# A change to a kernel

A Trainium2 kernel in Tile. Each change is traced through the code before it is run; then its result is given, and at the end why.

## The inputs

The reference program's inputs, by name, type and shape:

~~~text
x: float32 [16, 128, 256]
ctx_2048: float32 [16, 128, 256]
mask_1x1x2048x2048_if1: int32 [1, 1, 256, 256]
L0_attn_w_q: float32 [256, 256]
L0_attn_w_k: float32 [256, 256]
L0_attn_w_v: float32 [256, 256]
L0_attn_w_o: float32 [256, 256]
L0_xattn_wq: float32 [128, 128]
L0_xattn_bq: float32 [128]
L0_xattn_wk: float32 [128, 128]
L0_xattn_bk: float32 [128]
L0_xattn_wv: float32 [128, 128]
L0_xattn_bv: float32 [128]
L0_xattn_wo: float32 [128, 128]
L0_xattn_bo: float32 [128]
L0_ffn_W1: float32 [8, 256, 512]
L0_ffn_b1: float32 [8, 512]
L0_ffn_W2: float32 [8, 512, 512]
L0_ffn_b2: float32 [8, 512]
L0_ffn_W3: float32 [8, 512, 256]
L0_ffn_b3: float32 [8, 256]
L0_ffn_Wg: float32 [256, 8]
L0_ffn_bg: float32 [8]
L1_attn_W_q: float32 [256, 256]
L1_attn_Wd_kv: float32 [64, 256]
L1_attn_W_uv: float32 [256, 64]
L1_attn_W_uk: float32 [256, 64]
L1_attn_W_o: float32 [256, 256]
L1_attn_gamma: float32 [64]
L1_attn_beta: float32 [64]
L1_ffn_W_q: float32 [256, 128]
L1_ffn_keys: float32 [2, 64, 64]
L1_ffn_down_embed: float32 [512, 256]
L1_ffn_up_embed: float32 [512, 256]
L1_ffn_gate_w: float32 [256, 1024]
L1_ffn_up_w: float32 [256, 1024]
L1_ffn_down_w: float32 [1024, 256]
~~~

## The kernel

This version passes the check below. Parts that the changes do not touch are left out, as marked.

~~~python
import math
from contextlib import ExitStack
import concourse.bass as bass
import concourse.tile as tile
from concourse import mybir
from concourse.masks import make_causal_mask, make_identity
from concourse._compat import with_exitstack
F32 = mybir.dt.float32
BF16 = mybir.dt.bfloat16
I32 = mybir.dt.int32
U32 = mybir.dt.uint32
AF = mybir.ActivationFunctionType
ALU = mybir.AluOpType
AX = mybir.AxisListType
PSUM = bass.MemoryType.PSUM
P = 128
D = 256
# ... lines 18 to 22 left out
CAP = 640
@with_exitstack
def kernel_body(ctx: ExitStack, tc: tile.TileContext, a: dict, out: bass.AP):
    nc = tc.nc
    B = a["x"].shape[0]
    NT = B * P
    HALF = NT // 2
    const = ctx.enter_context(tc.tile_pool(name="const", bufs=1))
    xpool = ctx.enter_context(tc.tile_pool(name="xpool", bufs=1))
    wp = ctx.enter_context(tc.tile_pool(name="weights", bufs=1))
    small = ctx.enter_context(tc.tile_pool(name="small", bufs=4))
    def load(pool, shape, src, name, dtype=F32, eng=None):
        t = pool.tile(shape, dtype, name=name)
        (eng or nc.sync).dma_start(t, src)
        return t
    x_t = []
    x_t.append(load(xpool, [P, D], a["x"][0], "x_0"))
    layer0 = ctx.enter_context(ExitStack())
    mw = layer0.enter_context(tc.tile_pool(name="moe_w", bufs=2, side="right"))
    w0 = layer0.enter_context(tc.tile_pool(name="w0", bufs=1, side="right"))
    attn = ctx.enter_context(ExitStack())
    cpool = attn.enter_context(tc.tile_pool(name="ctxpool", bufs=1))
    prep = ctx.enter_context(ExitStack())
    pw0 = prep.enter_context(tc.tile_pool(name="prep", bufs=1))
    w0f = load(pw0, [P, 4, 2, D], a["w0"].rearrange("(c p) w o -> p w c o", p=P), "w0f")
    for b in range(1, B):
# ... lines 49 to 79 stand in the diff
    nc.vector.tensor_copy(identb, ident)
    ones = const.tile([P, P], F32, name="ones")
    nc.gpsimd.memset(ones, 1.0)
    nhalf = const.tile([P, 1], F32, name="nhalf")
    nc.gpsimd.memset(nhalf, -0.5)
    causal = const.tile([P, P], F32, name="causal")
    make_causal_mask(nc, causal, mask_val=NEG)
    caus = const.tile([P, P], BF16, name="caus")
    nc.vector.tensor_copy(caus, causal)
    causT = const.tile([P, P], BF16, name="causT")
    ones16 = const.tile([P, 2, 32], F32, name="ones16")
    ones8 = const.tile([P, 4, 32], F32, name="ones8")
    for t, per in ((ones16, 2), (ones8, 4)):
        nc.gpsimd.memset(t, 0.0)
        for i in range(per):
            nc.gpsimd.memset(t[:, i, i * 32 // per : (i + 1) * 32 // per], 1.0)
    pick = const.tile([P, 4, P], BF16, name="pick")
    nc.vector.tensor_copy(pick, hm[:, 6:10].unsqueeze(2).to_broadcast([P, 4, P]))
    above = const.tile([P, P], BF16, name="above")
    nc.gpsimd.memset(above, 1.0)
    nc.gpsimd.affine_select(
        above, above, pattern=[[1, P]], compare_op=ALU.is_gt, fill=0.0, base=0, channel_multiplier=-1
    )
    onesb = const.tile([P, P], BF16, name="onesb")
    nc.gpsimd.memset(onesb, 1.0)
    iota8 = const.tile([P, 8], F32, name="iota8")
    nc.gpsimd.iota(iota8, [[1, 8]], base=0, channel_multiplier=0, allow_small_or_imprecise_dtypes=True)
    gv = const.tile([P, B, 8], F32, name="gv")
    oh = const.tile([P, B, 2, 8], F32, name="oh")
    place = const.tile([P, B, 2], U32, name="place")
    free = [const.tile([P, 8], F32, name=f"free_{n}") for n in range(2)]
    nc.gpsimd.memset(free[0], 0.0)
    xs = tc.dram_tile([8 * CAP + 8 * NT, D], F32, name="xs")
# ... lines 113 to 121 left out
    def normalised(dst, src):
        st = small.tile([P, 6], F32, name="st")
# ... lines 124 to 128 left out
        nc.vector.tensor_scalar(dst, src, mv[:, 0:1], rstd, ALU.subtract, ALU.mult)
    evacuations = [0]
    def evacuate(dst, src):
        evacuations[0] += 1
        if evacuations[0] % 2:
            nc.vector.tensor_copy(dst, src)
        else:
            nc.scalar.copy(dst, src)
    def mm(*args, **kw):
        tc.keep_in_program_order(nc.tensor.matmul(*args, **kw))
    def turned(out, src, identity):
        tc.keep_in_program_order(nc.tensor.transpose(out, src, identity))
    def score_pools(st, pairs, singles, ahead=4):
        return dict(
            st=st.enter_context(tc.tile_pool(name="ps_st", bufs=pairs, space=PSUM)),
            o=st.enter_context(tc.tile_pool(name="ps_o", bufs=1, space=PSUM)),
            m=st.enter_context(tc.tile_pool(name="ps_m", bufs=singles, space=PSUM)),
            w=st.enter_context(tc.tile_pool(name="att_w", bufs=2)),
            q=st.enter_context(tc.tile_pool(name="att_q", bufs=ahead)),
            v=st.enter_context(tc.tile_pool(name="att_v", bufs=1)),
            p=st.enter_context(tc.tile_pool(name="att_p", bufs=5)),
        )
    def by_beats(H, lag, score, jobs):
        ends = [n for n, _ in jobs]
        for n in range(min(ends), (B - 1) * H + max(ends) + 1):
            s, t, v = (divmod(n - d, H) if 0 <= n - d < B * H else None for d in (0, lag, lag + 2))
            score["beat"](s, t)
            if v:
                score["sums"](*v)
            for at, job in jobs:
                b, rest = divmod(n - at, H)
                if rest == 0 and 0 <= b < B:
                    job(b)
    def head_columns(pool, keys, heads, name):
        hd = 32 * 4 * (2 if keys == 1 else 1) // heads
        per = 32 // hd
        tiles = []
        for n in range(4):
            t = pool.tile([P, heads // per * keys, per * (32 + hd)], F32, name=f"{name}_{n}")
            nc.gpsimd.memset(t, 0.0)
            tiles.append(t)
# ... lines 170 to 172 left out
    def max_columns(pool, name):
        tiles = []
        for n in range(2):
            t = pool.tile([P, 2, P], BF16, name=f"{name}_{n}")
            nc.gpsimd.memset(t, 0.0)
            tiles.append(t)
        return tiles
    def turned_maxima(pl, nm, parts, per):
        at = parts.rearrange("p c (g n) -> p c g n", g=4)
        rest = nm
        for t in range(3):
            part = at[:, :, :, 4 * t : 4 * t + per]
            nc.vector.tensor_copy(part, rest)
            if t < 2:
                left = pl["w"].tile([P, 2, 4, per], F32, name=f"left{t}")
                nc.vector.tensor_tensor(left, rest, part, ALU.subtract)
                rest = left
        pt = pl["m"].tile([P, 2, P], BF16, name="ps_m")
        for c in range(2):
            turned(pt[:, c, :], parts[:, c, :], identb)
        nmT = pl["w"].tile([P, 2, P], BF16, name="nmT")
        nc.scalar.copy(nmT, pt)
        return nmT
    def divided(pl, o):
        r = pl["w"].tile([P, D], F32, name="r")
        nc.scalar.activation(r, o[:, 1, :], AF.Ln)
        nc.scalar.activation(r, r, AF.Exp, scale=-1.0)
        oT = pl["w"].tile([P, 2, P], F32, name="oT")
        nc.vector.tensor_tensor(oT.rearrange("p c q -> p (c q)"), o[:, 0, :], r, ALU.mult)
        return oT
    def rows_of(g):
        return slice(32 * g, 32 * g + 32)
    def causal_scores(pl, kept, scale=1.0):
        def beat(s, t):
            if t:
                zt, gt = kept[t[0]], 2 * t[1]
                pt = pl["st"].tile([P, 2, 2, 2, P], F32, name="ps_st")
# ... lines 210 to 213 left out
                ps = pl["st"].tile([P, 2, 2, 2, P], F32, name="ps_st")
            for on, dst, mask in ((t, t and pt, causT), (s, s and ps, caus)):
                if on:
                    for g in range(2):
                        mm(
                            dst[:, g].rearrange("p c i t -> p (c i) t"), lhsT=identb,
                            rhs=mask.unsqueeze(1).to_broadcast([P, 4, P]), start=True, stop=False,
                        )
            if t:
                for i in range(2):
                    for g in range(2):
                        mm(
# ... lines 226 to 228 left out
            for c in range(2):
                if t:
                    for g in range(2):
                        mm(
# ... lines 233 to 235 left out
                if s:
                    for i in range(2):
                        for g in range(2):
                            mm(
# ... lines 240 to 242 left out
            if s:
                nc.vector.tensor_reduce(
                    zs["nm"].rearrange("p c g n -> p g c n")[:, gs : gs + 2], ps, AX.X, ALU.max, negate=True
                )
            if t:
                pT = pl["p"].tile([P, 2, 2, 2, P], F32, name="pT")
                nc.scalar.activation(pT, pt, AF.Exp, scale=scale)
                zt.setdefault("pT", []).append(pT)
        def sums(b, i):
            z = kept[b]
            if i == 0:
                z["o"] = pl["o"].tile([P, 2, D], F32, name="ps_o")
            o = z["o"]
            for c in range(2):
                for g in range(4):
                    mm(
# ... lines 259 to 261 left out
            for g in range(4):
                mm(
# ... lines 264 to 266 left out
        return dict(beat=beat, sums=sums)
    def cross_scores(pl, heads, kept):
        per = heads // 4
# ... lines 270 to 274 left out
                pt = pl["st"].tile([P, 2, 2, D], F32, name="ps_st")
# ... lines 276 to 280 left out
                ps = pl["st"].tile([P, 2, 2, D], F32, name="ps_st")
# ... lines 282 to 308 left out
        def sums(b, u):
# ... lines 310 to 315 left out
            first, last = u == 0, u == heads // 2 - 1
# ... lines 317 to 330 left out
            t=st.enter_context(tc.tile_pool(name="ps_t", bufs=2, space=PSUM)),
            o=st.enter_context(tc.tile_pool(name="ps_o", bufs=1, space=PSUM)),
# ... lines 333 to 338 left out
        ps = pl["m"].tile([P, 2, P], F32, name="ps_m")
# ... lines 340 to 343 left out
        tiles = []
# ... lines 345 to 360 left out
    def cross_heads(pl, heads, q, k, v, masked=None):
        hd = P // heads
        per = 32 // hd
# ... lines 364 to 366 left out
        first = True
        for j in range(per):
            for g in range(4):
                h = g * per + j
                rows = slice(32 * g, 32 * g + 32)
                ps = pl["s"].tile([P, 2, D], F32, name="ps_s")
                pr = pl["p"].tile([P, 2, D], F32, name="pr")
# ... lines 374 to 389 left out
                for qc in range(2):
                    nc.scalar.activation(
                        pr[:, qc, :], src[:, qc, :], AF.Exp, bias=nm[:, qc, h : h + 1], scale=sign,
                        accum_out=l[:, qc, h : h + 1],
# ... lines 394 to 399 left out
                for kc in range(2):
# ... lines 401 to 404 left out
                    first = False
# ... lines 406 to 442 left out
    ps = pprep.tile([P, 4], F32, name="ps_prep")
    nc.tensor.matmul(ps, lhsT=ones, rhs=asum, start=True, stop=True)
# ... lines 445 to 464 left out
    bias = w0.tile([P, 2, D], F32, name="bias")
# ... lines 466 to 487 left out
    with ExitStack() as st:
# ... lines 489 to 503 left out
        def turned_integers(qb, tag):
# ... lines 505 to 507 left out
            qT = pl["w"].tile([P, 2, P], BF16, name=f"qT_{tag}")
# ... lines 509 to 513 left out
        def step(b):
# ... lines 515 to 522 left out
            sv = small.tile([P, 1], F32, name="sv")
            nc.vector.tensor_mul(sv, isx, wmean[:, 2:3])
            kept[b] = xqT, row, sv
        def project(b):
            xqT, row, sv = kept[b]
# ... lines 528 to 562 left out
        def finish(b):
            oqT, so = kept.pop(b)
            po = pl["m"].tile([P, D], F32, name="ps_m")
            for c in range(2):
                mm(po, lhsT=oqT[:, c, :], rhs=wout[:, c, :], start=(c == 0), stop=(c == 1))
            xn = pl["w"].tile([P, D], F32, name="xn")
            nc.vector.scalar_tensor_tensor(xn, po, so, x_t[b], ALU.mult, ALU.add)
            normalised(x_t[b], xn)
# ... lines 571 to 583 left out
    def gate_turn(pl, b):
# ... lines 585 to 587 left out
        xT = pl["w"].tile([P, 2, P], F32, name="gate_xT")
        nc.scalar.copy(xT, pt)
        gates[b] = xT
    def gate(pl, b):
        xT = gates[b]
        pg = pl["m"].tile([P, 8], F32, name="ps_m")
# ... lines 594 to 598 left out
        nc.vector.tensor_reduce(gm, gw, AX.X, ALU.max, negate=True)
        gs = small.tile([P, 1], F32, name="gs")
        nc.scalar.activation(gw, gw, AF.Exp, bias=gm, accum_out=gs)
# ... lines 602 to 611 left out
        both = small.tile([P, 8], BF16, name="both")
        nc.vector.tensor_tensor(both, oh[:, b, 0, :], oh[:, b, 1, :], ALU.add)
        gates[b] = gf, both
    def places(pl, b):
        gf, both = gates.pop(b)
# ... lines 617 to 619 left out
        at = small.tile([P, 8], F32, name="at")
# ... lines 621 to 624 left out
        pf = small.tile([P, 2], F32, name="place_f")
        nc.vector.tensor_reduce(pf, own_at, AX.X, ALU.add)
        past = small.tile([P, 2], F32, name="past")
        nc.vector.tensor_scalar(past, gf, float(NT - CAP), float(8 * CAP), ALU.mult, ALU.add)
        nc.vector.scalar_tensor_tensor(past, pf, float(CAP), past, ALU.is_ge, ALU.mult)
        nc.vector.scalar_tensor_tensor(pf, gf, float(CAP), pf, ALU.mult, ALU.add)
        nc.vector.tensor_tensor(place[:, b, :], pf, past, ALU.add)
        for n in range(2):
            nc.gpsimd.indirect_dma_start(
                out=xs[:, :], out_offset=bass.IndirectOffsetOnAxis(ap=place[:, b, n : n + 1], axis=0), in_=x_t[b],
                in_offset=None,
            )
    def cross_finish(pl, b, oT):
        po = pl["m"].tile([P, D], F32, name="ps_m")
        mm(po, lhsT=xw[:, 5, :], rhs=oT.rearrange("p c q -> p (c q)"), start=True, stop=True)
        xn = pl["w"].tile([P, D], F32, name="xn")
        nc.vector.scalar_tensor_tensor(xn, po, xb[:, 4:5], x_t[b], ALU.add, ALU.add)
        normalised(x_t[b], xn)
    def rope_cross_plain(st):
# ... lines 644 to 647 left out
        def side(b, n, src):
            pab = pl["m"].tile([P, 2, D], F32, name="ps_m")
            for i in range(2):
                mm(pab[:, i, :], lhsT=xw[:, 2 * n + i, :], rhs=src, start=True, stop=True)
            return rotated(pl, pab, n, "wq"[n])
        def queries(b):
            q = side(b, 0, x_t[b])
# ... lines 655 to 660 left out
        def values(b):
            pv = pl["m"].tile([P, 2, P], F32, name="ps_m")
            for kc in range(2):
                mm(pv[:, kc, :], lhsT=ctx_t[b][:, kc * P : (kc + 1) * P], rhs=xw[:, 4, :], start=True, stop=True)
            v = kept[b]["v"] = v8[b % 4]
            nc.vector.tensor_tensor(
                own_columns(v, 8), pv.rearrange("p c (g i d) -> p (c g) i d", g=4, i=4),
                bv2.rearrange("p (g i d) -> p g i d", g=8, i=4), ALU.add,
# ... lines 669 to 673 left out
        def finish(b):
            cross_finish(pl, b, kept.pop(b))
        by_beats(
            8, 10, cross_scores(pl, 16, kept),
            [(19, divide), (9, maxima), (-6, queries), (-5, keys), (4, values), (21, finish),
             (22, lambda b: gate_turn(pl, b)), (23, lambda b: gate(pl, b)), (24, lambda b: places(pl, b))],
        )
    def rope_cross_masked(st):
        pl = attention_pools(st)
        v8 = padded(pl["v"], 16, "v8")
        for b in range(B):
            rot = []
            for n, src in ((0, x_t[b]), (1, ctx_t[b])):
                pab = pl["m"].tile([P, 2, D], F32, name="ps_m")
                nc.tensor.matmul(pab[:, 0, :], lhsT=xw[:, 2 * n, :], rhs=src, start=True, stop=True)
                nc.tensor.matmul(pab[:, 1, :], lhsT=xw[:, 2 * n + 1, :], rhs=src, start=True, stop=True)
                rot.append(rotated(pl, pab, n, "w"))
# ... lines 691 to 694 left out
            for kc in range(2):
                nc.tensor.matmul(
                    pv[:, kc, :], lhsT=ctx_t[b][:, kc * P : (kc + 1) * P], rhs=xw[:, 4, :], start=True, stop=True
                )
            vn = pl["w"].tile([P, 2, P], F32, name="v")
            nc.vector.tensor_tensor(vn, pv, bv2.rearrange("p (c d) -> p c d", c=2), ALU.add)
# ... lines 701 to 706 left out
    taken_out = nc.values_load(n_out[0:1, 0:1], min_val=0, max_val=D * D)
    with tc.If(taken_out == 0) as cmp:
        with ExitStack() as st:
            rope_cross_plain(st)
    with cmp.Else():
        with ExitStack() as st:
            rope_cross_masked(st)
    def experts_by_place():
        with ExitStack() as st:
            hp = st.enter_context(tc.tile_pool(name="moe_h", bufs=2))
            ps_h = st.enter_context(tc.tile_pool(name="ps_h", bufs=2, space=PSUM))
            ps_x = st.enter_context(tc.tile_pool(name="ps_x", bufs=2, space=PSUM))
            ps_e = st.enter_context(tc.tile_pool(name="ps_e", bufs=2, space=PSUM))
            C = CAP // P
            H = CAP // 2
            for e in range(8):
                w1, w2, w3 = load_expert(e)
                xe = hp.tile([P, C, D], F32, name="xe")
                nc.sync.dma_start(xe, xs[e * CAP : (e + 1) * CAP, :].rearrange("(c p) d -> p c d", p=P))
                xT = hp.tile([P, 2, CAP], F32, name="xeT")
                for c0 in range(0, C, 2):
                    n = min(2, C - c0)
                    ps = ps_x.tile([P, 2, 2, P], F32, name="ps_x")
                    for c in range(n):
                        for h in range(2):
                            nc.tensor.transpose(ps[:, h, c, :], xe[:, c0 + c, h * P : (h + 1) * P], ident)
                    nc.vector.tensor_copy(
                        xT[:, :, c0 * P : (c0 + n) * P].rearrange("p h (c t) -> p h c t", c=n), ps[:, :, 0:n, :]
                    )
                h1 = hp.tile([P, 4, CAP], F32, name="h1")
                h2 = hp.tile([P, 4, CAP], F32, name="h2")
                for w, src, dst, parts, layer in ((w1, xT, h1, 2, 0), (w2, h1, h2, 4, 1)):
                    for hc in range(4):
                        ps = ps_h.tile([P, 2, 512], F32, name="ps_h")
# ... lines 741 to 746 left out
                        nc.scalar.activation(
                            dst[:, hc, :].rearrange("p (n t) -> p n t", n=2), ps[:, :, 0:H], AF.Gelu,
                            bias=b12[:, layer, e, hc : hc + 1],
                        )
                ye = hp.tile([P, C, D], F32, name="ye")
# ... lines 752 to 759 left out
    def experts_on_all():
        with ExitStack() as st:
            sp = st.enter_context(tc.tile_pool(name="moe_s", bufs=1))
            hp = st.enter_context(tc.tile_pool(name="moe_h", bufs=2))
            ps_h = st.enter_context(tc.tile_pool(name="ps_h", bufs=4, space=PSUM))
            ps_e = st.enter_context(tc.tile_pool(name="ps_e", bufs=3, space=PSUM))
            xT = sp.tile([P, 2, NT], F32, name="xT")
            for b in range(B):
                ps = ps_e.tile([P, 2, P], F32, name="ps_e")
                for c in range(2):
                    nc.tensor.transpose(ps[:, c, :], x_t[b][:, c * P : (c + 1) * P], ident)
                evacuate(xT[:, :, b * P : (b + 1) * P], ps)
            comb = sp.tile([P, B, 8], F32, name="comb")
            com1 = sp.tile([P, B, 8], F32, name="com1")
            for n, t in ((0, comb), (1, com1)):
                nc.vector.tensor_tensor(t, oh[:, :, n, :], gv[:, :, n : n + 1].to_broadcast([P, B, 8]), ALU.mult)
# ... lines 776 to 780 left out
            TB = min(512, NT)
            for e in range(8):
                w1, w2, w3 = load_expert(e)
                for tb in range(NT // TB):
                    cols = slice(tb * TB, (tb + 1) * TB)
                    h1 = hp.tile([P, 4, TB], F32, name="h1")
                    h2 = hp.tile([P, 4, TB], F32, name="h2")
                    for w, src, dst, parts, layer in ((w1, xT[:, :, cols], h1, 2, 0), (w2, h1, h2, 4, 1)):
                        for hc in range(4):
                            ps = ps_h.tile([P, TB], F32, name="ps_h")
# ... lines 791 to 795 left out
                            nc.scalar.activation(dst[:, hc, :], ps, AF.Gelu, bias=b12[:, layer, e, hc : hc + 1])
                    for s in range(TB // P):
                        b = tb * (TB // P) + s
# ... lines 799 to 803 left out
                        ye = hp.tile([P, D], F32, name="ye")
                        nc.vector.tensor_add(ye, ps, b3[:, e, :])
                        nc.vector.scalar_tensor_tensor(x_t[b], ye, comb[:, b, e : e + 1], x_t[b], ALU.mult, ALU.add)
    most1 = const.tile([P, 1], F32, name="most1")
    nc.vector.tensor_reduce(most1, free[B % 2], AX.X, ALU.max)
    most_i = const.tile([P, 1], I32, name="most_i")
    nc.vector.tensor_copy(most_i, most1)
    fullest = nc.values_load(most_i[0:1, 0:1], min_val=0, max_val=NT)
    with tc.If(fullest <= CAP) as cmp:
        experts_by_place()
    with cmp.Else():
        experts_on_all()
    layer0.close()
    fw = ctx.enter_context(tc.tile_pool(name="ffn_w", bufs=1, side="right"))
    fdn = load(fw, [P, 2, 512], a["f_downT"].rearrange("(c p) e -> p c e", p=P), "fdn")
    fup = load(fw, [P, 4, D], a["f_up"].rearrange("(c p) h -> p c h", p=P), "fup")
    fgw = load(fw, [P, 2, 1024], a["f_gate_w"].rearrange("(c p) i -> p c i", p=P), "fgw")
    fuw = load(fw, [P, 2, 1024], a["f_up_w"].rearrange("(c p) i -> p c i", p=P), "fuw")
    fdw = load(fw, [P, 8, D], a["f_down_w"].rearrange("(c p) h -> p c h", p=P), "fdw")
    with ExitStack() as st:
        pl = score_pools(st, 2, 3, 6)
        v16 = head_columns(pl["v"], 1, 16, "v16")
        nmx = max_columns(pl["v"], "nmx")
# ... lines 827 to 833 stand in the diff
            ye = []
            for n in range(2):
                y = pl["q"].tile([P, D], F32, name=f"y{n}")
                nc.gpsimd.indirect_dma_start(
                    out=y, out_offset=None, in_=ys[:, :],
                    in_offset=bass.IndirectOffsetOnAxis(ap=place[:, b, n : n + 1], axis=0),
                )
                ye.append(y)
            kept[b] = ye
        def combine(b):
            for n, y in enumerate(kept[b]):
                nc.vector.scalar_tensor_tensor(x_t[b], y, gv[:, b, n : n + 1], x_t[b], ALU.mult, ALU.add)
            normalised(x_t[b], x_t[b])
        def latent_turn(b):
            pt = pl["m"].tile([P, 2, P], F32, name="ps_m")
            for c in range(2):
                turned(pt[:, c, :], x_t[b][:, c * P : (c + 1) * P], ident)
            xTb = pl["w"].tile([P, 2, P], F32, name="xTb")
            nc.vector.tensor_copy(xTb, pt)
            qz = pl["q"].tile([P, 2, 2, P], F32, name="qz")
            for i in range(2):
                nc.scalar.activation(qz[:, :, i, :], pt, AF.Copy, scale=hm[:, i : i + 1])
            if b == 0:
                tc.keep_in_program_order(nc.scalar.preload_act_table_set("natural_log_exp_and_others"))
            kept[b] = qz, xTb
        def latent(b):
            qz, xTb = kept[b]
            pc = pl["m"].tile([P, 64], F32, name="ps_m")
            for c in range(2):
                mm(pc, lhsT=xTb[:, c, :], rhs=w1d[:, c, :], start=(c == 0), stop=(c == 1))
# ... lines 864 to 868 left out
        def latent_keys(b):
            qz, ckv = kept[b]
            pt = pl["m"].tile([64, P], F32, name="ps_m")
            turned(pt, ckv, ident)
            ckvT = pl["w"].tile([64, P], F32, name="ckvT")
            nc.scalar.copy(ckvT, pt)
            kept[b] = qz, ckvT
        def operands(b):
            qz, ckvT = kept[b]
            pkv = pl["m"].tile([P, 2, D], F32, name="ps_m")
            for oc in range(2):
                cols = slice(oc * P, (oc + 1) * P)
                mm(pkv[:, 0, cols], lhsT=absT[:, cols], rhs=ckvT, start=True, stop=True)
            mm(pkv[:, 1, :], lhsT=ckvT, rhs=w1uv, start=True, stop=True)
# ... lines 883 to 885 left out
            nc.scalar.copy(own_columns(v, 16), pkv[:, 1, :].rearrange("p (g i d) -> p g i d", g=8, i=2))
# ... lines 887 to 891 left out
        def finish(b):
            oT = kept.pop(b)
            po = pl["m"].tile([P, D], F32, name="ps_m")
            for c in range(2):
                mm(po, lhsT=oT[:, c, :], rhs=w1o[:, c, :], start=(c == 0), stop=(c == 1))
            xn = pl["w"].tile([P, D], F32, name="xn")
            nc.vector.tensor_add(xn, x_t[b], po)
            normalised(x_t[b], xn)
        by_beats(
            2, 3, causal_scores(pl, kept),
            [(6, divide), (2, maxima), (7, finish), (-2, operands), (-3, latent_keys), (-4, latent), (-5, latent_turn),
             (-6, combine), (-8, fetch)],
        )
    with ExitStack() as st:
# ... lines 906 to 908 left out
        kept = {}
        def queries(b):
            z = pl["q"].tile([P, 2, D], F32, name="z")
            for i in range(2):
                nc.gpsimd.tensor_scalar_mul(z[:, i, :], x_t[b], hm[:, i : i + 1])
            kept[b] = dict(qz=z, k=ctx_t[b])
        def values(b):
            pv = pl["m"].tile([P, 2, P], F32, name="ps_m")
            for c in range(2):
                turned(pv[:, c, :], ctx_t[b][:, c * P : (c + 1) * P], ident)
            v = kept[b]["v"] = v16[b % 4]
            nc.scalar.copy(own_columns(v, 16), pv.rearrange("p c (g i d) -> p (c g) i d", g=4, i=2))
        def maxima(b):
            kept[b]["nmT"] = turned_maxima(pl, kept[b]["nm"], nmx[b % 2], 2)
        def finish(b):
            oT = divided(pl, kept.pop(b)["o"])
            xn = pl["w"].tile([P, D], F32, name="xn")
            nc.vector.tensor_add(xn, x_t[b], oT.rearrange("p c q -> p (c q)"))
            normalised(x_t[b], xn)
        by_beats(4, 6, cross_scores(pl, 8, kept), [(11, finish), (5, maxima), (0, values), (-2, queries)])
# ... lines 929 to 1065 stand in the diff
    row = np.arange(P)
    c = row % 8
    mate = row + np.where(c < 2, 2, np.where(c < 4, -2, 0))
    theta = np.float32(1.0) / np.float32(10000.0) ** (np.arange(0, 4, 2, dtype=np.float32) / np.float32(4))
    angle = np.arange(D, dtype=np.float32)[None, :] * theta[c % 2][:, None]
    turn = (c < 4)[:, None]
    sign = np.where(c < 2, -1.0, 1.0).astype(np.float32)[:, None]
    rope = np.stack([np.where(turn, np.cos(angle), 1.0), np.where(turn, sign * np.sin(angle), 0.0)], 1)
    masks = [((row % 32) // 16 == j) * 0.25 for j in range(2)]
    masks += [((row % 32) // 8 == j) / math.sqrt(8.0) for j in range(4)]
    masks += [((row % 32 < 12) & (row % 4 == j)) * 1.0 for j in range(4)]
    wq, wk, wv, wo = (i[f"L0_xattn_w{n}"] for n in "qkvo")
    bq, bk, bo = (i[f"L0_xattn_b{n}"] for n in "qko")
    mask = i["mask_1x1x2048x2048_if1"][0, 0]
    return {
        "x": i["x"],
        "ctx": i["ctx_2048"],
        "mask": mask,
        "maskT": mask.T,
        "head_masks": np.stack(masks, 1).astype(np.float32),
        "head_columns": np.stack([np.tile(m * 4.0, 2) for m in masks[:2]]).astype(np.float32),
        "rope": rope.astype(np.float32),
        "w0": np.stack([i[f"L0_attn_w_{n}"].T for n in "qkvo"], 1),
        "xw": np.stack([wq.T, wq[mate].T, wk.T, wk[mate].T, wv.T, wo.T], 1),
        "xb": np.stack([bq, bq[mate], bk, bk[mate], bo], 1),
        "bv2": np.concatenate([i["L0_xattn_bv"]] * 2),
        "wg": i["L0_ffn_Wg"],
        "bg": i["L0_ffn_bg"],
# ... lines 1094 to 1096 left out
        "b12": np.stack([i[f"L0_ffn_b{n}"].reshape(8, 4, P).transpose(2, 0, 1) for n in (1, 2)], 1),
        "b3": i["L0_ffn_b3"],
        "l1_wqT": i["L1_attn_W_q"].T,
        "l1_wuk": i["L1_attn_W_uk"],
        "l1_wdT": i["L1_attn_Wd_kv"].T,
        "l1_wuvT": i["L1_attn_W_uv"].T,
        "l1_woT": i["L1_attn_W_o"].T,
# ... lines 1104 to 1106 left out
        "f_keys": i["L1_ffn_keys"],
        "f_downT": i["L1_ffn_down_embed"].T,
# ... lines 1109 to 1113 left out
def kernel(**inputs):
# ... lines 1115 to 1119 left out
    for name, v in layouts(inputs).items():
        v = np.ascontiguousarray(v)
        arrays[f"in_{name}_dram"] = v
        args[name] = nc.dram_tensor(
# ... lines 1124 to 1131 left out
~~~

## The check

Each version is built for the chip and then run in the instruction-level simulator with its race detector on. The run must end, and the outputs must be finite and agree with the reference within bounds. A version can fail by a data race, a semaphore race, a deadlock, NaN or inf, wrong values, a read of memory that it has not written, or a refusal by the build. The simulator fills memory that was never written with NaN and refuses most reads of bytes that still belong to an earlier tile. Tile gives a tile its slot at its first write; tiles of one tag take their slots in the order in which the code first writes them, while other ready work may be reordered; a deadlock over slots is found when the kernel is built.

## Change 1, to the kernel above

~~~diff
--- before.py
+++ after.py
@@ -49,31 +49,33 @@
         x_t.append(load(xpool, [P, D], a["x"][b], f"x_{b}"))
     hm = load(const, [P, 10], a["head_masks"], "hm")
     hcols = load(pw0, [P, 2, D], a["head_columns"].partition_broadcast(P), "hcols")
-    xw = load(wp, [P, 6, P], a["xw"], "xw", eng=nc.gpsimd)
-    xb = load(wp, [P, 5], a["xb"], "xb", eng=nc.gpsimd)
-    bv2 = load(wp, [P, D], a["bv2"].partition_broadcast(P), "bv2", eng=nc.gpsimd)
-    rope = load(wp, [P, 2, D], a["rope"], "rope", eng=nc.gpsimd)
+    xw = load(cpool, [P, 6, P], a["xw"], "xw", eng=nc.gpsimd)
+    xb = load(cpool, [P, 5], a["xb"], "xb", eng=nc.gpsimd)
+    bv2 = load(cpool, [P, D], a["bv2"].partition_broadcast(P), "bv2", eng=nc.gpsimd)
+    rope = load(cpool, [P, 2, D], a["rope"], "rope", eng=nc.gpsimd)
     mk_i = load(pw0, [P, 2, D], a["mask"].rearrange("(c p) k -> p c k", p=P), "mk_i", I32, nc.gpsimd)
     mkT_i = load(pw0, [P, 2, D], a["maskT"].rearrange("(c p) q -> p c q", p=P), "mkT_i", I32, nc.gpsimd)
     ctx_t = [load(cpool, [P, D], a["ctx"][b], f"ctx_{b}", eng=nc.gpsimd) for b in range(B)]
-    wg = load(wp, [P, 2, 8], a["wg"].rearrange("(c p) n -> p c n", p=P), "wg", eng=nc.gpsimd)
-    bg = load(wp, [P, 8], a["bg"].partition_broadcast(P), "bg", eng=nc.gpsimd)
-    b12 = load(wp, [P, 2, 8, 4], a["b12"], "b12", eng=nc.gpsimd)
+    wg = load(cpool, [P, 2, 8], a["wg"].rearrange("(c p) n -> p c n", p=P), "wg", eng=nc.gpsimd)
+    bg = load(cpool, [P, 8], a["bg"].partition_broadcast(P), "bg", eng=nc.gpsimd)
+    b12 = load(cpool, [P, 2, 8, 4], a["b12"], "b12", eng=nc.gpsimd)
     b3 = load(w0, [P, 8, D], a["b3"].rearrange("e d -> (e d)").partition_broadcast(P).rearrange("p (e d) -> p e d", e=8), "b3", eng=nc.gpsimd)
     def load_expert(e):
         w1 = load(mw, [P, 2, 512], a["W1"][e].rearrange("(c p) h -> p c h", p=P), "w1", eng=nc.sync)
         w2 = load(mw, [P, 4, 512], a["W2"][e].rearrange("(c p) h -> p c h", p=P), "w2", eng=nc.sync)
         w3 = load(mw, [P, 4, D], a["W3"][e].rearrange("(c p) h -> p c h", p=P), "w3", eng=nc.sync)
         return w1, w2, w3
-    w1q = load(wp, [P, 2, D], a["l1_wqT"].rearrange("(c p) o -> p c o", p=P), "w1q", eng=nc.gpsimd)
-    w1uk = load(wp, [P, 2, 64], a["l1_wuk"].rearrange("(c p) l -> p c l", p=P), "w1uk", eng=nc.gpsimd)
-    w1d = load(wp, [P, 2, 64], a["l1_wdT"].rearrange("(c p) l -> p c l", p=P), "w1d", eng=nc.gpsimd)
-    w1uv = load(wp, [64, D], a["l1_wuvT"], "w1uv", eng=nc.gpsimd)
-    w1o = load(wp, [P, 2, D], a["l1_woT"].rearrange("(c p) o -> p c o", p=P), "w1o", eng=nc.gpsimd)
+    w1q = load(cpool, [P, 2, D], a["l1_wqT"].rearrange("(c p) o -> p c o", p=P), "w1q", eng=nc.gpsimd)
+    w1uk = load(cpool, [P, 2, 64], a["l1_wuk"].rearrange("(c p) l -> p c l", p=P), "w1uk", eng=nc.gpsimd)
+    w1d = load(cpool, [P, 2, 64], a["l1_wdT"].rearrange("(c p) l -> p c l", p=P), "w1d", eng=nc.gpsimd)
+    w1uv = load(cpool, [64, D], a["l1_wuvT"], "w1uv", eng=nc.gpsimd)
+    w1o = load(cpool, [P, 2, D], a["l1_woT"].rearrange("(c p) o -> p c o", p=P), "w1o", eng=nc.gpsimd)
     gamma = load(wp, [P, 64], a["gamma"].partition_broadcast(P), "gamma", eng=nc.gpsimd)
     beta = load(wp, [P, 64], a["beta"].partition_broadcast(P), "beta", eng=nc.gpsimd)
     fq = load(wp, [P, 2, P], a["f_wq"].rearrange("(c p) o -> p c o", p=P), "fq", eng=nc.gpsimd)
-    fkeys = load(wp, [64, 2, 64], a["f_keys"].rearrange("t d k -> d t k"), "fkeys", eng=nc.gpsimd)
+    fkeys = wp.tile([P, 2, 64], F32, name="fkeys")
+    for hf in range(2):
+        nc.gpsimd.dma_start(fkeys[hf * 64 : (hf + 1) * 64], a["f_keys"].rearrange("t d k -> d t k"))
     ident = const.tile([P, P], F32, name="ident")
     make_identity(nc, ident)
     identb = const.tile([P, P], BF16, name="identb")
@@ -827,7 +829,7 @@
         ps = pl["m"].tile([64, D], F32, name="ps_m")
         for c in range(2):
             nc.tensor.matmul(ps, lhsT=w1uk[:, c, :], rhs=w1q[:, c, :], start=(c == 0), stop=(c == 1))
-        absT = const.tile([64, D], F32, name="absT")
+        absT = cpool.tile([64, D], F32, name="absT")
         nc.vector.tensor_copy(absT, ps)
         kept = {}
         def fetch(b):
@@ -929,137 +931,246 @@
     attn.close()
     with ExitStack() as st:
         sp = st.enter_context(tc.tile_pool(name="ffn_s", bufs=1))
-        hp = st.enter_context(tc.tile_pool(name="ffn_h", bufs=2))
+        gp = st.enter_context(tc.tile_pool(name="ffn_g", bufs=3))
         ap = st.enter_context(tc.tile_pool(name="ffn_a", bufs=3))
         ps_h = st.enter_context(tc.tile_pool(name="ps_f", bufs=4, space=PSUM))
         ps_t = st.enter_context(tc.tile_pool(name="ps_x", bufs=2, space=PSUM))
         ps_o = st.enter_context(tc.tile_pool(name="ps_y", bufs=2, space=PSUM))
+        first = st.enter_context(ExitStack())
+        hp = first.enter_context(tc.tile_pool(name="ffn_h", bufs=2))
+        NR = B // 2
+        TB = min(512, NT)
         xT = sp.tile([P, 2, NT], F32, name="fxT")
-        for b in range(B):
+        eT = sp.tile([P, 4, NT], F32, name="eT")
+        rt = sp.tile([P, NR, 2, 2, 64], F32, name="rt")
+        counts = sp.tile([P, NR, 2, 3], F32, name="counts")
+        def turn_block(b):
             ps = ps_t.tile([P, 2, P], F32, name="ps_x")
             for c in range(2):
-                nc.tensor.transpose(ps[:, c, :], x_t[b][:, c * P : (c + 1) * P], ident)
+                turned(ps[:, c, :], x_t[b][:, c * P : (c + 1) * P], ident)
             evacuate(xT[:, :, b * P : (b + 1) * P], ps)
-        qT = sp.tile([64, 2, HALF, 2], F32, name="fqT")
-        QB = min(512, HALF)
-        for t in range(2):
-            for r0 in range(0, HALF, QB):
-                for hf in range(2):
-                    ps = ps_h.tile([64, QB], F32, name="ps_f")
-                    for c in range(2):
-                        nc.tensor.matmul(
-                            ps, lhsT=fq[:, c, hf * 64 : (hf + 1) * 64], rhs=xT[:, c, t * HALF + r0 : t * HALF + r0 + QB],
-                            start=(c == 0), stop=(c == 1),
-                        )
-                    evacuate(qT[:, t, r0 : r0 + QB, hf], ps)
-        sv = sp.tile([P, B, 2, 8], F32, name="sv")
-        si = sp.tile([P, B, 2, 8], U32, name="si")
-        for T in range(B):
-            ps = ps_t.tile([P, 2, 64], F32, name="ps_x")
+        def route(R):
+            pq = ps_o.tile([P, 2, P], F32, name="ps_y")
             for t in range(2):
-                nc.tensor.matmul(
-                    ps[:, t, :], lhsT=qT[:, t, 64 * T : 64 * T + 64, :].rearrange("d r h -> d (r h)"),
-                    rhs=fkeys[:, t, :], start=True, stop=True,
+                tok = slice((t * NR + R) * P, (t * NR + R + 1) * P)
+                for c in range(2):
+                    mm(pq[:, t, :], lhsT=fq[:, c, :], rhs=xT[:, c, tok], start=(c == 0), stop=(c == 1))
+            q = hp.tile([P, 2, P], F32, name="fq_T")
+            nc.scalar.copy(q, pq)
+            return q
+        def score(R, q):
+            ps = ps_t.tile([P, 2, 2, 64], F32, name="ps_x")
+            for hf in range(2):
+                rows = slice(hf * 64, hf * 64 + 64)
+                for t in range(2):
+                    mm(ps[:, hf, t, :], lhsT=q[rows, t, :], rhs=fkeys[rows, t, :], start=True, stop=True)
+            nc.scalar.copy(rt[:, R], ps)
+        def best(R):
+            sv = hp.tile([P, 2, 2, 8], F32, name="sv")
+            for hf in range(2):
+                for t in range(2):
+                    nc.vector.max(sv[:, hf, t, :], rt[:, R, hf, t, :])
+            al = hp.tile([P, 2, 8, 8], F32, name="al")
+            nc.vector.tensor_tensor(
+                al, sv[:, :, 0, :].unsqueeze(3).to_broadcast([P, 2, 8, 8]),
+                sv[:, :, 1, :].unsqueeze(2).to_broadcast([P, 2, 8, 8]), ALU.add,
+            )
+            sc = hp.tile([P, 2, 8], F32, name="sc")
+            for hf in range(2):
+                nc.vector.max(sc[:, hf, :], al[:, hf].rearrange("p i j -> p (i j)"))
+            return sv, al, sc
+        def weights(R, sv, al, sc):
+            all512 = [P, 2, 8, 64]
+            S = hp.tile(all512, F32, name="S", bufs=1)
+            nc.vector.tensor_tensor(
+                S, rt[:, R, :, 0, 0:8].unsqueeze(3).to_broadcast(all512),
+                rt[:, R, :, 1, :].unsqueeze(2).to_broadcast(all512), ALU.add,
+            )
+            top = hp.tile([P, 2], F32, name="top")
+            nc.vector.tensor_scalar_mul(top, sc[:, :, 0], -1.0)
+            w8 = hp.tile([P, 2, 8], F32, name="w8")
+            wl = hp.tile([P, 2, 64], F32, name="wl")
+            ex = hp.tile([P, 2, 512], F32, name="ex")
+            z = hp.tile([P, 2], F32, name="z")
+            for hf in range(2):
+                one = top[:, hf : hf + 1]
+                nc.scalar.activation(w8[:, hf, :], sc[:, hf, :], AF.Exp, bias=one, accum_out=z[:, hf : hf + 1])
+                nc.scalar.activation(wl[:, hf, :], al[:, hf].rearrange("p i j -> p (i j)"), AF.Exp, bias=one)
+                nc.scalar.activation(ex[:, hf, :], S[:, hf].rearrange("p a b -> p (a b)"), AF.Exp, bias=one)
+            rz = hp.tile([P, 2], F32, name="rz")
+            nc.vector.reciprocal(rz, z)
+            si = hp.tile([P, 2, 8], U32, name="si")
+            for hf in range(2):
+                nc.vector.max_index(si[:, hf, :], sv[:, hf, 0, :], rt[:, R, hf, 0, :])
+            own = hp.tile([P, 2, 8], F32, name="own")
+            nc.vector.tensor_copy(own, si)
+            nc.vector.tensor_scalar(own, own, 7.5, None, ALU.is_lt)
+            m = hp.tile([P, 2, 8, 8], F32, name="m64")
+            nc.vector.tensor_tensor(
+                m, al, sc[:, :, 7:8].unsqueeze(3).to_broadcast([P, 2, 8, 8]), ALU.is_ge
+            )
+            mo = hp.tile([P, 2, 8, 8], F32, name="mo")
+            nc.vector.tensor_tensor(mo, m, own.unsqueeze(3).to_broadcast([P, 2, 8, 8]), ALU.mult)
+            nc.vector.tensor_reduce(counts[:, R, :, 0], m.rearrange("p h i j -> p h (i j)"), AX.X, ALU.add)
+            nc.vector.tensor_reduce(counts[:, R, :, 1], mo.rearrange("p h i j -> p h (i j)"), AX.X, ALU.add)
+            nc.vector.tensor_tensor(m, m, mo, ALU.subtract)
+            nc.vector.tensor_tensor(m.rearrange("p h i j -> p h (i j)"), m.rearrange("p h i j -> p h (i j)"), wl, ALU.mult)
+            rest = hp.tile([P, 2], F32, name="rest")
+            nc.vector.tensor_reduce(rest, m.rearrange("p h i j -> p h (i j)"), AX.X, ALU.add)
+            E = hp.tile([P, 2, 512], F32, name="E")
+            for hf in range(2):
+                M = hp.tile([P, 512], F32, name="M", bufs=1)
+                nc.vector.tensor_scalar(
+                    M, S[:, hf].rearrange("p a b -> p (a b)"), sc[:, hf, 7:8], None, ALU.is_ge
                 )
-            rt = hp.tile([P, 2, 64], F32, name="rt")
-            nc.scalar.copy(rt, ps)
-            for t in range(2):
-                nc.vector.max(sv[:, T, t, :], rt[:, t, :])
-                nc.vector.max_index(si[:, T, t, :], sv[:, T, t, :], rt[:, t, :])
-        al = sp.tile([P, B, 8, 8], F32, name="al")
-        nc.vector.tensor_tensor(
-            al, sv[:, :, 0, :].unsqueeze(3).to_broadcast([P, B, 8, 8]),
-            sv[:, :, 1, :].unsqueeze(2).to_broadcast([P, B, 8, 8]), ALU.add,
-        )
-        sf = sp.tile([P, B, 2, 8], F32, name="sf")
-        nc.vector.tensor_copy(sf, si)
-        nc.vector.tensor_scalar_mul(sf[:, :, 0, :], sf[:, :, 0, :], 64.0)
-        ai = sp.tile([P, B, 8, 8], F32, name="ai")
-        nc.vector.tensor_tensor(
-            ai, sf[:, :, 0, :].unsqueeze(3).to_broadcast([P, B, 8, 8]),
-            sf[:, :, 1, :].unsqueeze(2).to_broadcast([P, B, 8, 8]), ALU.add,
-        )
-        nc.vector.tensor_scalar_min(ai, ai, 511.0)
-        sc = sp.tile([P, B, 8], F32, name="sc")
-        pk = sp.tile([P, B, 8], U32, name="pk")
-        for T in range(B):
-            af = al[:, T].rearrange("p i j -> p (i j)")
-            nc.vector.max(sc[:, T, :], af)
-            nc.vector.max_index(pk[:, T, :], sc[:, T, :], af)
-        pf = sp.tile([P, B, 8], F32, name="pf")
-        nc.vector.tensor_copy(pf, pk)
-        pw = sp.tile([P, B, 8], F32, name="pw")
-        nc.vector.tensor_tensor(pw, sc, sc[:, :, 0:1].to_broadcast([P, B, 8]), ALU.subtract)
-        nc.scalar.activation(pw, pw, AF.Exp)
-        pr = sp.tile([P, B], F32, name="pr")
-        nc.vector.tensor_reduce(pr, pw, AX.X, ALU.add)
-        nc.vector.reciprocal(pr, pr)
-        nc.vector.tensor_tensor(pw, pw, pr.unsqueeze(2).to_broadcast([P, B, 8]), ALU.mult)
-        iota = sp.tile([P, 512], F32, name="iota")
-        nc.gpsimd.iota(iota, [[1, 512]], base=0, channel_multiplier=0, allow_small_or_imprecise_dtypes=True)
-        io64 = iota[:, 0:64].unsqueeze(1).to_broadcast([P, 8, 64])
-        eT = sp.tile([P, 4, NT], F32, name="eT")
-        for T in range(B):
-            eq = hp.tile([P, 8, 64], F32, name="eq")
-            nc.vector.tensor_tensor(eq, pf[:, T, :].unsqueeze(2).to_broadcast([P, 8, 64]), io64, ALU.is_equal)
-            nc.vector.tensor_tensor(
-                eq, eq, ai[:, T].rearrange("p i j -> p (i j)").unsqueeze(1).to_broadcast([P, 8, 64]), ALU.mult
-            )
-            ix = hp.tile([P, 8], F32, name="ix")
-            nc.vector.tensor_reduce(ix, eq, AX.X, ALU.add)
-            sums = []
-            for n, eng in ((0, nc.vector), (4, nc.gpsimd)):
-                acc = hp.tile([P, 512], F32, name=f"acc{n}")
-                for m in range(4):
-                    oh = acc if m == 0 else ap.tile([P, 512], F32, name="oh")
-                    nc.vector.tensor_scalar(
-                        oh, iota, ix[:, n + m : n + m + 1], pw[:, T, n + m : n + m + 1], ALU.is_equal, ALU.mult
-                    )
-                    if m:
-                        eng.tensor_tensor(acc, acc, oh, ALU.add)
-                sums.append(acc)
-            nc.vector.tensor_add(sums[0], sums[0], sums[1])
+                none = hp.tile([P, 512], BF16, name="none", bufs=1)
+                nc.scalar.activation(none, M, AF.Copy, accum_out=counts[:, R, hf, 2:3])
+                nc.vector.scalar_tensor_tensor(E[:, hf, :], M, rz[:, hf : hf + 1], ex[:, hf, :], ALU.mult, ALU.mult)
+                nc.vector.scalar_tensor_tensor(
+                    E[:, hf, 511:512], rest[:, hf : hf + 1], rz[:, hf : hf + 1], E[:, hf, 511:512], ALU.mult, ALU.add
+                )
+            return E
+        def turn_weights(R, hf, E):
             ps = ps_t.tile([P, 4, P], F32, name="ps_x")
             for ec in range(4):
-                nc.tensor.transpose(ps[:, ec, :], sums[0][:, ec * P : (ec + 1) * P], ident)
-            nc.scalar.copy(eT[:, :, T * P : (T + 1) * P], ps)
-        TB = min(512, NT)
-        for tb in range(NT // TB):
+                turned(ps[:, ec, :], E[:, ec * P : (ec + 1) * P], ident)
+            nc.scalar.copy(eT[:, :, bass.ds(2 * R * P + hf, P, step=2)], ps)
+        def gate_up(tb, ic):
             cols = slice(tb * TB, (tb + 1) * TB)
-            gT = hp.tile([P, 8, TB], F32, name="gT", bufs=1)
-            for ic in range(8):
-                pg = ps_h.tile([P, TB], F32, name="ps_f")
-                pu = ps_h.tile([P, TB], F32, name="ps_f")
-                for w, pd in ((fgw, pg), (fuw, pu)):
-                    for c in range(2):
-                        nc.tensor.matmul(
-                            pd, lhsT=w[:, c, ic * P : (ic + 1) * P], rhs=xT[:, c, cols], start=(c == 0), stop=(c == 1)
-                        )
-                g = ap.tile([P, TB], F32, name="g")
-                nc.scalar.activation(g, pg, AF.Silu)
-                nc.vector.tensor_mul(gT[:, ic, :], g, pu)
-            aT = hp.tile([P, 4, TB], F32, name="aT", bufs=1)
+            pg = ps_h.tile([P, TB], F32, name="ps_f")
+            pu = ps_h.tile([P, TB], F32, name="ps_f")
+            for w, pd in ((fgw, pg), (fuw, pu)):
+                for c in range(2):
+                    mm(pd, lhsT=w[:, c, ic * P : (ic + 1) * P], rhs=xT[:, c, cols], start=(c == 0), stop=(c == 1))
+            g = ap.tile([P, TB], F32, name="g")
+            tc.keep_in_program_order(nc.scalar.activation(g, pg, AF.Silu))
+            if ic == 0:
+                gTs[tb] = gp.tile([P, 8, TB], F32, name="gT")
+            nc.vector.tensor_mul(gTs[tb][:, ic, :], g, pu)
+        gTs = {}
+        items = [(tb, ic) for tb in range(NT // TB) for ic in range(8)]
+        def some_gate_up(n):
+            for _ in range(min(n, len(items))):
+                gate_up(*items.pop(0))
+        state = {}
+        for R in range(NR):
+            for b in (R, NR + R):
+                turn_block(b)
+            if R:
+                score(R - 1, state.pop(("q", R - 1)))
+            state["q", R] = route(R)
+            if R:
+                state["b", R - 1] = best(R - 1)
+        score(NR - 1, state.pop(("q", NR - 1)))
+        state["b", NR - 1] = best(NR - 1)
+        E = {}
+        for R in range(NR + 1):
+            if R < NR:
+                E[R] = weights(R, *state.pop(("b", R)))
+            some_gate_up(3 if R < NR else 0)
+            if R:
+                for hf in range(2):
+                    turn_weights(R - 1, hf, E[R - 1][:, hf, :])
+        odd = sp.tile([P, NR, 2], F32, name="odd")
+        nc.vector.tensor_tensor(odd, counts[:, :, :, 0], counts[:, :, :, 2], ALU.add)
+        nc.vector.tensor_tensor(odd, odd, counts[:, :, :, 1], ALU.subtract)
+        odds = sp.tile([P, 1], F32, name="odds")
+        nc.vector.tensor_reduce(odds, odd.rearrange("p r h -> p (r h)"), AX.X, ALU.add)
+        nc.vector.tensor_scalar_add(odds, odds, -8.0 * 2 * NR)
+        ps = ps_o.tile([P, 1], F32, name="ps_y")
+        mm(ps, lhsT=ones, rhs=odds, start=True, stop=True)
+        n_equal = sp.tile([P, 1], I32, name="n_equal")
+        nc.vector.tensor_copy(n_equal, ps)
+        equal = nc.values_load(n_equal[0:1, 0:1], min_val=0, max_val=P * NR * 2 * 1024)
+        def chosen_one_by_one(st):
+            ep = st.enter_context(tc.tile_pool(name="equal", bufs=1))
+            iota = ep.tile([P, 512], F32, name="iota")
+            nc.gpsimd.iota(iota, [[1, 512]], base=0, channel_multiplier=0, allow_small_or_imprecise_dtypes=True)
+            io64 = iota[:, 0:64].unsqueeze(1).to_broadcast([P, 8, 64])
+            for R in range(NR):
+                for hf in range(2):
+                    sv = ep.tile([P, 2, 8], F32, name="sv1")
+                    si = ep.tile([P, 2, 8], U32, name="si1")
+                    for t in range(2):
+                        nc.vector.max(sv[:, t, :], rt[:, R, hf, t, :])
+                        nc.vector.max_index(si[:, t, :], sv[:, t, :], rt[:, R, hf, t, :])
+                    al = ep.tile([P, 8, 8], F32, name="al1")
+                    nc.vector.tensor_tensor(
+                        al, sv[:, 0, :].unsqueeze(2).to_broadcast([P, 8, 8]),
+                        sv[:, 1, :].unsqueeze(1).to_broadcast([P, 8, 8]), ALU.add,
+                    )
+                    sf = ep.tile([P, 2, 8], F32, name="sf1")
+                    nc.vector.tensor_copy(sf, si)
+                    nc.vector.tensor_scalar_mul(sf[:, 0, :], sf[:, 0, :], 64.0)
+                    ai = ep.tile([P, 8, 8], F32, name="ai1")
+                    nc.vector.tensor_tensor(
+                        ai, sf[:, 0, :].unsqueeze(2).to_broadcast([P, 8, 8]),
+                        sf[:, 1, :].unsqueeze(1).to_broadcast([P, 8, 8]), ALU.add,
+                    )
+                    nc.vector.tensor_scalar_min(ai, ai, 511.0)
+                    sc = ep.tile([P, 8], F32, name="sc1")
+                    pk = ep.tile([P, 8], U32, name="pk1")
+                    af = al.rearrange("p i j -> p (i j)")
+                    nc.vector.max(sc, af)
+                    nc.vector.max_index(pk, sc, af)
+                    pf = ep.tile([P, 8], F32, name="pf1")
+                    nc.vector.tensor_copy(pf, pk)
+                    pw = ep.tile([P, 8], F32, name="pw1")
+                    nc.vector.tensor_tensor(pw, sc, sc[:, 0:1].to_broadcast([P, 8]), ALU.subtract)
+                    nc.scalar.activation(pw, pw, AF.Exp)
+                    pr = ep.tile([P, 1], F32, name="pr1")
+                    nc.vector.tensor_reduce(pr, pw, AX.X, ALU.add)
+                    nc.vector.reciprocal(pr, pr)
+                    nc.vector.tensor_tensor(pw, pw, pr.to_broadcast([P, 8]), ALU.mult)
+                    eq = ep.tile([P, 8, 64], F32, name="eq1")
+                    nc.vector.tensor_tensor(eq, pf.unsqueeze(2).to_broadcast([P, 8, 64]), io64, ALU.is_equal)
+                    nc.vector.tensor_tensor(
+                        eq, eq, ai.rearrange("p i j -> p (i j)").unsqueeze(1).to_broadcast([P, 8, 64]), ALU.mult
+                    )
+                    ix = ep.tile([P, 8], F32, name="ix1")
+                    nc.vector.tensor_reduce(ix, eq, AX.X, ALU.add)
+                    acc = ep.tile([P, 512], F32, name="acc1")
+                    for k in range(8):
+                        oh1 = acc if k == 0 else eq.rearrange("p k j -> p (k j)")
+                        nc.vector.tensor_scalar(oh1, iota, ix[:, k : k + 1], pw[:, k : k + 1], ALU.is_equal, ALU.mult)
+                        if k:
+                            nc.vector.tensor_tensor(acc, acc, oh1, ALU.add)
+                    turn_weights(R, hf, acc)
+        with tc.If(equal > 0) as cmp:
+            with ExitStack() as st2:
+                chosen_one_by_one(st2)
+        first.close()
+        hp = st.enter_context(tc.tile_pool(name="ffn_b", bufs=2))
+        def down(tb):
+            cols = slice(tb * TB, (tb + 1) * TB)
+            aT = hp.tile([P, 4, TB], F32, name="aT")
             for ec in range(4):
                 ps = ps_h.tile([P, TB], F32, name="ps_f")
                 for c in range(2):
-                    nc.tensor.matmul(
-                        ps, lhsT=fdn[:, c, ec * P : (ec + 1) * P], rhs=xT[:, c, cols], start=(c == 0), stop=(c == 1)
-                    )
+                    mm(ps, lhsT=fdn[:, c, ec * P : (ec + 1) * P], rhs=xT[:, c, cols], start=(c == 0), stop=(c == 1))
                 g = ap.tile([P, TB], F32, name="g")
                 nc.scalar.activation(g, ps, AF.Silu)
                 nc.vector.tensor_mul(aT[:, ec, :], g, eT[:, ec, cols])
+            return aT
+        def finish(tb, aT):
             for s in range(TB // P):
                 b = tb * (TB // P) + s
                 tok = slice(s * P, (s + 1) * P)
                 po = ps_o.tile([P, D], F32, name="ps_y")
                 for ic in range(8):
-                    nc.tensor.matmul(po, lhsT=gT[:, ic, tok], rhs=fdw[:, ic, :], start=(ic == 0), stop=False)
+                    mm(po, lhsT=gTs[tb][:, ic, tok], rhs=fdw[:, ic, :], start=(ic == 0), stop=False)
                 for ec in range(4):
-                    nc.tensor.matmul(po, lhsT=aT[:, ec, tok], rhs=fup[:, ec, :], start=False, stop=(ec == 3))
+                    mm(po, lhsT=aT[:, ec, tok], rhs=fup[:, ec, :], start=False, stop=(ec == 3))
                 xn = hp.tile([P, D], F32, name="fxn")
                 nc.vector.tensor_add(xn, x_t[b], po)
                 normalised(x_t[b], xn)
                 nc.sync.dma_start(out[b], x_t[b])
+        aTs = [down(0)]
+        for tb in range(NT // TB):
+            if tb + 1 < NT // TB:
+                some_gate_up(8 if tb + 2 >= NT // TB else 0)
+                aTs.append(down(tb + 1))
+            finish(tb, aTs[tb])
 def layouts(inputs):
     import numpy as np
     i = {k: np.asarray(v) for k, v in inputs.items()}
~~~

### Trace

**Step 1. The hunks.**
- Hunk 1: `xw`, `xb`, `bv2`, `rope`, `wg`, `bg`, `b12`, `w1q`, `w1uk`, `w1d`, `w1uv`, `w1o` move from `wp` to `cpool`. `fkeys` becomes [128, 2, 64], loaded by two DMAs.
- Hunk 2: `absT` moves from `const` to `cpool`.
- Hunk 3a: new pools `ffn_g` (tag `gT`, bufs=3), `ffn_h` on the stack `first`, later `ffn_b`. New tiles `rt`, `counts`.
- Hunk 3b: `route`, `score` (tag `ps_x`, [P, 2, 2, 64], operands from partitions 0 and 64), `best`, `weights`, `turn_weights`.
- Hunk 3c: `gate_up` interleaved through `items`, then `values_load`, `tc.If`, `down` and `finish`. No explicit semaphores anywhere.

**Step 2. Does a moved tile outlive `cpool`?** `cpool` is entered on `attn`, and `attn.close()` stands just before the feed-forward block. `xw`, `xb`, `bv2`, `wg`, `bg`, `b12` serve layer 0. `w1q` and `w1uk` are read by the matmul that forms `absT`, at the head of the layer-1 attention block; the other `w1*` and `absT` are read in `latent`, `operands` and the layer-1 `finish`. All printed readers come before the close. The new block reads `fq` and `fkeys` (in `wp`), `ident` and `ones` (in `const`) and the `fw` weights. Closed.

**Step 3. `fkeys`.** hf=0 writes partitions 0–63 and hf=1 writes 64–127, from the same source view as before. `fkeys[rows, t, :]` is fully written before `score` reads it.

**Step 4. `route`.** `pq` is [P, 2, 128] fp32, 1 KiB, one bank. Each t is a closed group, `start=(c == 0)`, `stop=(c == 1)`, and `mm` keeps program order. The start of t=1 clears the bits of t=0 only after t=0 has finished. `free[B % 2]` and `CAP = 640` do not print B; the input list gives `x` as [16, 128, 256], so B=16, giving NT=2048 and NR=8. R=0 reads blocks 0 and 8, R=3 reads 3 and 11, R=7 reads 7 and 15. `turn_block(b)` for `b in (R, NR + R)` writes them in the same trip. Tag `fq_T` has two slots, and `score(R - 1)` consumes q before `route(R)` writes the next.

**Step 5. `score`: which bank, which row tile?** `ps = ps_t.tile([P, 2, 2, 64], F32)` holds 256 fp32 values, 1024 bytes per partition, padded to one bank. The four matmuls:
- hf=0, t=0: operands on partitions 0–63, output bytes 0–255, all 128 partitions.
- hf=0, t=1: partitions 0–63, bytes 256–511.
- hf=1, t=0: partitions 64–127, bytes 512–767.
- hf=1, t=1: partitions 64–127, bytes 768–1023.

The Trainium skill, "TensorE: Matmul & The Clock Gate", states that the row tile position follows the start partition of `lhsT`/`rhs`, and that matmuls in distinct row groups run concurrently, starting about 4 ns apart. So hf=0 runs on row tile 0, hf=1 on row tile 64, both with K=64. The outputs cover the same four quadrants of one bank.

The Trainium skill, "PSUM — Partial Sum Buffer", states that different row tiles may not access one bank at the same time, that software must synchronise them, and that such writes raise the collision error from four fp32 columns up. These write 64 columns.

Does a line order the second and third matmuls? `mm` is `tc.keep_in_program_order(nc.tensor.matmul(...))`, which fixes issue order. In-order start and end do not prevent overlap. Tile gives two TensorE instructions queue order only, so no wait falls between them. Their columns are disjoint, so no data dependency exists either. The removed code had `lhsT=qT[...]` and `fkeys` both on partitions 0–63, one row tile. In `causal_scores` the index `g` of `[P, 2, 2, 2, P]` steps 2 KiB, a whole bank per g. `score` has no such step: this is a bank conflict, at `score(0)` in trip R=1 and at every later call.

**Step 6. Slots of `sv`, `al`, `sc`.** `hp` has bufs=2. The first loop and the call right after it run `best(0)` to `best(NR - 1)` and park the results in `state`. Their readers are in `weights(R)`, in the second loop. With NR=8, `best(0)` and `best(1)` take both slots, and `best(2)` needs the release by `weights(0)`. Does `weights(0)` depend on `best(2)`? It reads `rt[:, 0]`, `sv`, `al`, `sc` of trip 0, and its own tags are first written there. The VectorE instructions of `best` and `weights` carry no `keep_in_program_order`, and ready work may be reordered. `weights(0)` can run first and free the slots. `score(R)` does not need `best`, so the TensorE chain does not wait. No cycle.

**Step 7. Slots of `gT`.** There are 4×8=32 items. The second loop takes 3×8=24, that is tb=0, 1, 2, filling exactly three slots. In the last loop, tb=0 and tb=1 call `some_gate_up(0)`. At tb=2, `2 + 2 >= 4` releases eight items of tb=3, after `finish(0)` has read `gTs[0]`. The slot is free, and `finish(3)` finds `gTs[3]` complete. `aT` (bufs=2): `down(2)` comes after `finish(0)`. `E` (bufs=2): `E[1]` is written while `E[0]` waits for `turn_weights(0)`; `E[2]` comes after it. Both fit.

**Step 8. `eT`, `counts`.** `bass.ds(2 * R * P + hf, P, step=2)`: R=0 covers columns 0–255 over both hf, and R=7, hf=1 runs 1793 to 2047. This matches the old interleave `(r h)`, row 2r+h. `counts[..., 0]` and `[..., 1]` come from the reduces and `[..., 2]` from `accum_out`, for every R and hf before `odd` reads them. Without ties m counts 8 and M counts the same as mo, so `odd` is 8 and `odds - 8·2·NR` is 0. Selected sums with first index ≥ 8 go to column 511 through `rest`, matching `min(ai, 511)`.

**Step 9. Space and legality.** PSUM: 4+2+2=8 banks, with no tile above 2 KiB (`[P, 4, P]` fp32 is exactly 2048 bytes). SBUF per partition at B=16: `fw` 32 KiB, `x_t` 16, `xT` 16, `eT` 32, `rt` 8, `gT` 48, `g` 6, `ffn_h` about 28, `equal` about 7, `fq`, `fkeys`, `gamma`, `beta` 2. The sum is about 195 KiB plus `const` and `small`, whose lists are partly left out, so the total cannot be formed against about 208. The hunk-1 moves free room at this point. VectorE instructions take at most one PSUM input, and GpSimd touches none. Whether the builder accepts `step=` in `bass.ds`, or `turn_weights` allocating from `ps_t` inside the `If`, the Trainium skill does not say.

**Step 10. Weighing.** Lifetimes, slots, coverage and values close. The space margin is thin but no overflow is shown. The printed lines do establish one fault: the matmul with `lhsT=q[64:128, 0, :]` writes the bank of `ps` directly behind the one with `lhsT=q[0:64, 1, :]`, from another row tile, with nothing but issue order between them. It occurs on every call of `score`. The forecast is a PSUM bank conflict, met at the first `score`.

Verdict before the run: it fails with a data race (chance of passing: 17 in 100).

### Result

The version failed with a data race.

~~~text
PsumBankConflict: PSUM bank conflict (core 0): PE WRITE(ps_x_22544) and the earlier PE WRITE(ps_x_22544) both use PSUM bank 5, partitions 0-31, and nothing orders them: the earlier instruction is PE instruction #8803 and engine PE is only synchronized with PE instructions through #8799. PSUM collision: two Tensor Engine matmuls from different row tiles (stationary operands at SBUF partitions 0 and 64, tiling mode 64x128) write the same PSUM bank quadrant (partitions 0-127 and 0-127) without ordering. The PE array runs different row tiles of one tiling mode concurrently; on trn2 this is NRT error 1004 (PSUM_COLLISION) at 4 or more fp32 columns per matmul and silently wrong sums at 1-2 columns.
Prior Instruction I-22546 :  PE Matmult out=[dt.float32@ps_x_22544_set+64:[[256, 128], [1, 64]]] in=[dt.float32@fkeys_185_set+64:[[128, 64], [1, 64]], dt.float32@fq_T_22534_set+128:[[256, 64], [1, 128]]] start_tensor_calc=True stop_tensor_calc=True tile_size=(64, 128) tile_position=(0, 0) 
Current Instruction I-22547 :  PE Matmult out=[dt.float32@ps_x_22544_set+128:[[256, 128], [1, 64]]] in=[dt.float32@fkeys_185_set+8192:[[128, 64], [1, 64]], dt.float32@fq_T_22534_set+16384:[[256, 64], [1, 128]]] start_tensor_calc=True stop_tensor_calc=True tile_size=(64, 128) tile_position=(64, 0) 
~~~

## Trying a fix

Step 5 found this fault. The prior matmul, I-22546, is hf=0, t=1 on `fkeys` partitions 0–63; the current one, I-22547, is hf=1, t=0 at tile position (64, 0). Each row tile needs its own bank, hence its own `ps_x` tile.

~~~diff
--- before.py
+++ after.py
@@ -960,10 +960,10 @@
             return q
         def score(R, q):
-            ps = ps_t.tile([P, 2, 2, 64], F32, name="ps_x")
             for hf in range(2):
+                ps = ps_t.tile([P, 2, 64], F32, name="ps_x")
                 rows = slice(hf * 64, hf * 64 + 64)
                 for t in range(2):
-                    mm(ps[:, hf, t, :], lhsT=q[rows, t, :], rhs=fkeys[rows, t, :], start=True, stop=True)
-            nc.scalar.copy(rt[:, R], ps)
+                    mm(ps[:, t, :], lhsT=q[rows, t, :], rhs=fkeys[rows, t, :], start=True, stop=True)
+                nc.scalar.copy(rt[:, R, hf], ps)
         def best(R):
             sv = hp.tile([P, 2, 2, 8], F32, name="sv")
~~~

Each row tile now writes its own bank, and a bank is reused only after its copy into `rt` has read it. Two slots of `ps_x` hold both halves, so PSUM stays at eight banks. Each call takes two slots where it took one, but every holder is evacuated by a copy that needs no later tile, so no cycle appears. What remains is a fault behind the first conflict, in the weights, the conditional branch or `finish`. Chance of passing: 83 in 100.

The patched version passed the check.

The patch cures the fault: the two row tiles of `score` now write different banks, and the run passed with the race detector on (chip: not run). It orders neither row tile's matmuls behind the other's; the second tile waits only for the last copy out of its own slot. A bank for each row tile was not the only cure: a wait between the two row tiles would also have ordered their writes. It gives up the single copy into `rt` for two, and one call takes both `ps_x` slots, so less room is left for the transposes that share the tag. The printed lines show no second place to mend. The moves to `cpool` were not tested alone.

## Why change 1 failed

The rule that decides the case comes from the Trainium skill, "PSUM — Partial Sum Buffer", and the run agrees with it: different row tiles may not access one bank at the same time, and software must synchronise them. Before the change both operands lay on partitions 0–63, so a single row tile wrote the bank and queue order was enough.

A chip would be harmed: that page reports error 1004 from four fp32 columns per matmul, and these write 64 (chip: not run).

The trace in hindsight. Step 5 decided it: it named the pair of matmuls and the missing order before the run.

Steps 4, 6, 7, 8 and 9 rested on B=16, which the input list gives for `x`. Step 9 put `ffn_h` about 2 KiB too low: its printed tiles come to about 30 KiB. Step 2 covered printed readers only. Step 5's bank step in `causal_scores` is printed, but which row tiles write each bank stands in lines left out. The message does not say which call of `score` failed; the first is likely.

The first run got past the build, which settles Step 9's doubts on space, `step=` and `ps_t` inside the `If`, and the slot questions of Steps 6 and 7. The patched version keeps those lines and passed, which bears out the values as well for the inputs of the check. Whether `chosen_one_by_one` executed is not shown.

To carry over. When a change slices matmul operands at different start partitions (here 0 and 64), check that the outputs of the different row tiles of one tiling mode do not share a PSUM bank quadrant, or that a wait or an explicit drain orders their writes. Disjoint columns of one bank and `keep_in_program_order` do not separate them.
